# A change to a kernel

A Trainium2 kernel in raw Bass. Each change is traced through the code before it is run; then its result is given, and at the end why.

## The inputs

The reference program's inputs, by name, type and shape:

~~~text
L0_attn_x: float32 [4, 512, 256]
L0_attn_pre_norm_w: float32 [256]
L0_attn_w_a: float32 [256, 256]
L0_attn_w_i: float32 [256, 256]
L0_attn_w_v: float32 [256, 256]
L0_attn_out_proj_w: float32 [256, 256]
L0_attn_decay_bias: float32 [256]
L0_attn_ffn_norm_w: float32 [256]
L0_attn_w_gate_up: float32 [256, 2048]
L0_attn_w_down: float32 [1024, 256]
L0_ffn_w_router: float32 [256, 8]
L0_ffn_w_fc: float32 [8, 256, 256]
L0_ffn_w_proj: float32 [8, 256, 256]
~~~

## The kernel

This version passes the check below. Parts that the changes do not touch are left out, as marked.

~~~python
import concourse.bass as bass
from concourse import mybir
from contextlib import ExitStack
ALU = mybir.AluOpType
ACT = mybir.ActivationFunctionType
F32 = mybir.dt.float32
F32R = mybir.dt.float32r
F16 = mybir.dt.float16
BF16 = mybir.dt.bfloat16
I32 = mybir.dt.int32
U32 = mybir.dt.uint32
AX = mybir.AxisListType
P = 128
SCAN = 64
LN_EPS = 1e-5
RMS_EPS = 1e-6
# ... lines 17 to 19 left out
KB = 1024
class Chain:
    def __init__(self, eng, sem):
        self.eng, self.sem, self.n = eng, sem, 0
    def step(self, ins):
        ins.then_inc(self.sem, 1)
        self.n += 1
        self.eng.wait_ge(self.sem, self.n)
def recurrent_moe_block(nc, x, pre_norm_w, w_a, w_i, w_v, out_proj_w, decay_bias, ffn_norm_w,
                        w_gate_up, w_down, w_router, w_fc, w_proj, out):
    B, S, D = x.shape
    E = w_router.shape[1]
    FF = w_down.shape[0]
    K = D // P
    J = S // P
    T = B * J
    M = FF // P
    TOP = 2
    XG = 4
    YB = 4
    N = T * P
    ROW = D + E
    NB = (TOP * T * P - E) // P + E
    assert D == 256 and S == 512 and K == 2 and J == 4 and B == 4 and M == 8 and E == 8 and NB == 39
    x_t = x.rearrange("b (j p) d -> b p j d", p=P)
    out_t = out.rearrange("b (j p) d -> b p j d", p=P)
    xh_dram = nc.dram_tensor("xh_dram", [N + P, ROW], F32, kind="Internal").ap()
    xh_t = xh_dram[0:N, 0:D].rearrange("(b j p) d -> b p j d", p=P, j=J)
    acc_dram = [nc.dram_tensor(f"acc{u}_dram", [N + P, D], F32, kind="Internal").ap() for u in range(2)]
    acc_t = [a[0:N].rearrange("(b j p) d -> b p j d", p=P, j=J) for a in acc_dram]
    with ExitStack() as ctx:
        def sem(name):
            return ctx.enter_context(nc.semaphore(name))
        ROOM = 212000
        arena = ctx.enter_context(nc.sbuf_tensor("arena", [P, ROOM // 4], F32))
        ORIGIN = nc.sbuf_base - ROOM
        top = [0]
        def room(size):
            at = top[0]
            top[0] = (at + size + 31) // 32 * 32
            assert top[0] <= ROOM, top[0]
            return at
        SIZE = {F32: 4, F32R: 4, F16: 2, BF16: 2, I32: 4, U32: 4}
        def put(name, shape, dt=F32, at=None):
            size = SIZE[dt]
            for n in shape[1:]:
                size *= n
            at = room(size) if at is None else at
            return nc.alloc_sbuf_tensor_at(name, shape, dt, offset=ORIGIN + at)
        pre_w, ffn_w, bias = put("pre_w", [P, K]), put("ffn_w", [P, K]), put("bias", [P, K])
# ... lines 70 to 80 stand in the diff
        Wr_two = put("Wr_two", [P, K, 2, E], F32R)
        stats, mv = put("stats", [P, T, 6]), put("mv", [P, T, 2])
        tv, rn1, nb1, negm = put("tv", [P, T]), put("rn1", [P, T]), put("nb1", [P, T]), put("negm", [P, T])
        q, q2, qt = put("q", [P, T]), put("q2", [P, T]), put("qt", [P, T])
        prob = put("prob", [P, TOP, T])
        gather_u = put("gather_u", [P, NB + 1], U32)
        expert_u = put("expert_u", [P, NB + 1], I32)
        one_of = put("one_of", [P, NB + 1, E])
        picks, p_slot = put("picks", [P, 2, E]), put("p_slot", [P, 4])
        w_tok = put("w_tok", [P, T, E])
        ssq, sn, rn2 = put("ssq", [P, T]), put("sn", [P, T]), put("rn2", [P, T])
        def halves(name, shape, hi, lo):
            return put(name + "_hi", shape, F32R, hi), put(name + "_lo", shape, F32R, lo), put(name + "_raw", shape, F32, lo)
        Wgu = halves("Wgu", [P, K, 2 * FF], room(16 * KB), room(16 * KB))
        Wd = halves("Wd", [P, M, D], room(8 * KB), room(8 * KB))
        Wfc_hi_at, Wfc_lo_at = room(16 * KB), room(16 * KB)
        Wfc = halves("Wfc", [P, E, K, D], Wfc_hi_at, Wfc_lo_at)
        Wpj_hi_at, Wpj_lo_at = room(16 * KB), room(16 * KB)
        Wpj = halves("Wpj", [P, E, K, D], Wpj_hi_at, Wpj_lo_at)
        Waiv_at = Wpj_lo_at
        Waiv = halves("Waiv", [P, K, 3 * D], Waiv_at, Waiv_at + 6 * KB)
        Wo = put("Wo", [P, K, D])
# ... lines 103 to 107 left out
        X = [put(f"X{b}", [P, J, D]) for b in range(B)]
# ... lines 109 to 120 left out
        moe_at = room(20 * KB - 256)
        at_lane = put("at_lane", [P, TOP * T, P], F16, moe_at)
        zero = put("zero", [P, ROW], F32, moe_at)
        id_block = put("id_block", [P, TOP * T, NB + 1], F16, moe_at + 8 * KB)
        h2_first = put("h2_first", [P, J, D], F32, moe_at + 8 * KB + 2560)
        junk_first = put("junk_first", [P, J, D], BF16, moe_at + 8 * KB + 2560)
        over = [moe_at + 12 * KB + 2560]
        def small(name, shape, dt=F32):
            size = SIZE[dt]
            for n in shape[1:]:
                size *= n
            at = over[0]
            over[0] = (at + size + 31) // 32 * 32
            return put(name, shape, dt, at)
        logit, lg2, tmp = small("logit", [P, T, E]), small("lg2", [P, T, E]), small("tmp", [P, T, E])
        best, first = small("best", [P, TOP, T]), small("first", [P, TOP, T])
        picked = put("picked", [P, TOP, T, E], F32, over[0] - 4 * T * E * 2 - 4 * T * TOP * 2)
        mask = small("mask", [P, TOP, T, E])
        both = small("both", [P, E, T], BF16)
        gap = small("gap", [P, T])
        upto, slot = small("upto", [P, E, T]), small("slot", [P, E, T])
# ... lines 142 to 153 stand in the diff
        xg = [small(f"xg{u}", [P, ROW]) for u in range(XG)]
        xgT = [(small(f"xgT{u}_hi", [P, K, P], F32R), small(f"xgT{u}_lo", [P, K, P], F32R)) for u in range(2)]
        act_e = [small(f"act_e{u}", [P, D]) for u in range(2)]
        aT = [(small(f"aT{u}_hi", [P, K, P], F32R), small(f"aT{u}_lo", [P, K, P], F32R)) for u in range(2)]
        yb = [small(f"yb{u}", [P, D]) for u in range(YB)]
        assert over[0] <= moe_at + 20 * KB - 256
        h2 = [h2_first] + [put("h2", [P, J, D], F32, cum_at)] * (B - 1)
        junk = [junk_first] + [put("junk", [P, J, D], BF16, cum_at)] * (B - 1)
        ps = ctx.enter_context(nc.psum_tensor("ps", [P, 8, 512], F32))
        x_loaded = [sem(f"x_loaded{b}") for b in range(B)]
        x_half = [sem(f"x_half{h}") for h in range(2)]
        pre_loaded, small_loaded = sem("pre_loaded"), sem("small_loaded")
        router_loaded, wo_loaded = sem("router_loaded"), sem("wo_loaded")
        consts_ready = sem("consts_ready")
        w_hi, w_lo, w_minus, we_lo = (sem("w_hi"), sem("w_lo"), sem("w_minus"), sem("we_lo"))
        dve_chain, pool_chain = sem("dve_chain"), sem("pool_chain")
        var_ready, rstd_ready = sem("var_ready"), sem("rstd_ready")
        xh_ready, xh_half = [sem(f"xh_ready{b}") for b in range(B)], sem("xh_half")
# ... lines 172 to 178 stand in the diff
        square_ready, sqrt_ready, signal_ready, rec_ready = (sem("square_ready"), sem("sqrt_ready"),
                                                             sem("signal_ready"), sem("rec_ready"))
        o_done, x1_done, ssq_ready, rn2_ready = sem("o_done"), sem("x1_done"), sem("ssq_ready"), sem("rn2_ready")
        h2_ready, h2T_done, h2T_hi, h2T_split = sem("h2_ready"), sem("h2T_done"), sem("h2T_hi"), sem("h2T_split")
        gap_ready, prob_ready, w_tok_ready, w_tok_stored = (sem("gap_ready"), sem("prob_ready"), sem("w_tok_ready"),
                                                            sem("w_tok_stored"))
        both_ready, count_done, count_taken = sem("both_ready"), sem("count_done"), sem("count_taken")
        block_ready, lane_ready = sem("block_ready"), sem("lane_ready")
        slots_done, routed, experts_ready = sem("slots_done"), sem("routed"), sem("experts_ready")
        g_done, u_done, sg_ready, gu_ready = sem("g_done"), sem("u_done"), sem("sg_ready"), sem("gu_ready")
        gu_hi, gu_split, down_done, down_added = sem("gu_hi"), sem("gu_split"), sem("down_done"), sem("down_added")
        down_half = sem("down_half")
        acc_added = [sem(f"acc_added{b}") for b in range(B)]
        xg_loaded = [sem(f"xg_loaded{u}") for u in range(XG)]
        t1_done, xg_hi, xg_split = sem("t1_done"), sem("xg_hi"), sem("xg_split")
        fc_done, relu_done, act_ready = sem("fc_done"), sem("relu_done"), sem("act_ready")
        t2_done, a_hi, a_split = sem("t2_done"), sem("a_hi"), sem("a_split")
        pj_done, p_ready, y_ready = sem("pj_done"), sem("p_ready"), sem("y_ready")
        y_added = [sem(f"y_added{u}") for u in range(2)]
        out_ready, out_stored = sem("out_ready"), sem("out_stored")
        def rows(w):
# ... lines 200 to 240 left out
        assert blocks_of(LAST)[-1] == NB - 1
# ... lines 242 to 259 left out
        def _(sp):
# ... lines 261 to 278 left out
            sp.dma_start(xh_dram[N:N + P], zero[:, :]).then_inc(zero_stored, 16)
            sp.dma_start(acc_dram[0][N:N + P], zero[:, 0:D]).then_inc(zero_stored, 16)
            sp.dma_start(acc_dram[1].rearrange("(n p) d -> p n d", p=P),
                         zero[:, None, 0:D].to_broadcast([P, T + 1, D])).then_inc(zero_stored, 16)
            sp.dma_start(acc_dram[0][0:N], x.rearrange("b s d -> (b s) d")).then_inc(x_copied, 16)
            sp.wait_ge(w_tok_ready, 1)
            sp.dma_start(xh_dram[0:N, D:ROW].rearrange("(t p) e -> p t e", p=P), w_tok[:, :, :]).then_inc(w_tok_stored, 16)
# ... lines 286 to 301 left out
        def _(pe):
# ... lines 303 to 318 left out
            def logits(c):
# ... lines 320 to 322 left out
                for j in range(J):
                    t = J * c + j
                    for k in range(K):
                        rows_hi, rows_lo = (hT[c][h][:, k, j * P:(j + 1) * P] for h in range(2))
                        product(ps[:, LOGIT, t * 2 * E:(t + 1) * 2 * E], rows_hi,
                                Wr_two[:, k, :, :].rearrange("p h e -> p (h e)"), k == 0, False, True)
                        last = product(ps[:, LOGIT, t * 2 * E:t * 2 * E + E], rows_lo, Wr_two[:, k, 0, :],
                                       False, k == K - 1, True)
                last.then_inc(logit_done, 1)
            def aiv(b, n):
                what, r = n // 2, n % 2
                if n == 0:
                    pe.wait_ge(hT_hi, K * (b + 1))
                p = 6 * b + n - 5
                if p >= 0:
                    pe.wait_ge(*rec_taken(p // 6, p % 6))
                col = what * D + r * P
                for m, (l, h) in enumerate(((0, 0), (1, 0), (0, 1))):
                    if b == 0 and m == 0 and r == 0:
                        pe.wait_ge(w_hi, what + 1)
                    if b == 0 and m == 1 and r == 0:
                        pe.wait_ge(w_lo, what + 1)
                    if n == 0 and m == 2:
                        pe.wait_ge(hT_split, K * (b + 1))
                    for k in range(K):
                        last = product(ps[:, rec_bank(b, n), :], Waiv[l][:, k, col:col + P], hT[b][h][:, k, :],
                                       m + k == 0, m == 2 and k == K - 1)
                last.then_inc(aiv_done, 1)
# ... lines 351 to 376 left out
            def count():
                pe.wait_ge(both_ready, 1)
                bothv = both[:, :, :].rearrange("p e t -> p (e t)")
                nc.tensor.matmul(ps[:, 7, 0:E * T], before[:, :], bothv, start=True, stop=True)
                nc.tensor.matmul(ps[:, 7, E * T:2 * E * T], ones_bf[:, :], bothv, start=True, stop=True).then_inc(count_done, 1)
            def slots():
                pe.wait_ge(gu_ready, 3)
                for k in range(TOP):
                    pe.wait_ge(block_ready, k + 1)
                    pe.wait_ge(lane_ready, 2 * k + 2)
                    for n in range(k * T, (k + 1) * T):
                        last = nc.tensor.matmul(ps[:, 6, 0:NB + 1], at_lane[:, n, :], id_block[:, n, :],
                                                start=n == 0, stop=n == TOP * T - 1)
                last.then_inc(slots_done, 1)
            def gate_up(d, side, part=None):
                b, m = divmod(d, M)
                if side == 0 and part in (None, 0):
# ... lines 394 to 403 left out
                    if d == LAST + 2:
                        pe.wait_ge(a_split, NB)
# ... lines 406 to 410 left out
                if side == 1 and part in (None, 0):
# ... lines 412 to 419 left out
                lo, hi = (0, len(steps)) if part is None else (3 * part, 3 * part + 3)
                for n in range(lo, hi):
                    l, h, k = steps[n]
                    last = product(ps[:, gu_bank(d) + side, :], Wgu[l][:, k, col:col + P], h2T[b % 2][h][:, k, :],
                                   n == 0, n == len(steps) - 1, part is not None)
                if hi == len(steps):
                    last.then_inc(g_done if side == 0 else u_done, 1)
            def gate_up_half(side, h):
# ... lines 428 to 430 left out
                if side == 0 and h == 1:
                    pe.wait_ge(y_ready, NB)
                cols = slice(h * S // 2, (h + 1) * S // 2)
# ... lines 434 to 456 left out
                    last.then_inc(down_done, 1)
                elif d == B * M - 1:
                    last.then_inc(down_half, 1)
            pe.wait_ge(consts_ready, 1)
            keep_clock(40, 7)
            transpose_x(0)
            keep_clock(12, 7)
            aiv(0, 0)
            aiv(0, 1)
            aiv(0, 2)
            aiv(0, 3)
            logits(0)
            transpose_x(1)
            aiv(0, 4)
            aiv(0, 5)
            transpose_x(2)
            aiv(1, 0)
            logits(1)
            aiv(1, 1)
            transpose_x(3)
            aiv(1, 2)
# ... lines 478 to 486 stand in the diff
                aiv(2, n)
            transpose_h2(0, 0)
            transpose_h2(0, 1)
            for n in range(5):
                aiv(3, n)
            for d in range(FIRST):
                if d != 2:
                    gate_up(d, 0)
                    gate_up(d, 1)
                if d == 1:
                    aiv(3, 5)
                    gate_up(2, 0)
                    gate_up(2, 1)
                if d == SLOTS:
                    slots()
                if d:
                    down(d - 1)
                if d == PROJECT_1:
                    output_projection(1, 0)
                    output_projection(1, 1)
                if d == TURN_1:
# ... lines 508 to 512 left out
            def load_experts(i):
                n = min(XG, NB - i)
                regs = sets[i // XG % 2][:n]
                pe.reg_load(regs, expert_u[0:1, i:i + n])
                for v, reg in enumerate(regs):
                    expert[i + v] = pe.snap(reg, min_val=0, max_val=E - 1)
# ... lines 519 to 528 left out
            def expert_in(i):
                if i < NB:
# ... lines 531 to 536 left out
                if 0 <= i - 2 < NB:
# ... lines 538 to 545 left out
            def expert_out(i):
                if 0 <= i - 1 < NB:
# ... lines 548 to 551 left out
                if i < NB:
# ... lines 553 to 561 left out
            for d in range(FIRST, B * M):
                if d <= LAST:
                    mine = blocks_of(d)
                    for v, i in enumerate(mine):
# ... lines 566 to 579 left out
                else:
                    if d == LAST + 1:
                        expert_in(NB)
                        gate_up(d, 0)
                        expert_out(NB)
                        gate_up(d, 1)
                        expert_in(NB + 1)
# ... lines 587 to 611 left out
        def _(act):
# ... lines 613 to 643 left out
            def split_h(c):
                act.wait_ge(xT_done, c + 1)
                if c == 3:
                    act.wait_ge(aiv_done, 6)
                for k in range(K):
                    A.activation(hT[c][0][:, k, :], ps[:, TX + k, :], ACT.Copy).then_inc(hT_hi, 1)
# ... lines 650 to 690 left out
            def probabilities():
                act.wait_ge(gap_ready, 1)
                for k, sign in enumerate((1.0, -1.0)):
                    A.activation(prob[:, k, :], gap[:, :], ACT.Sigmoid, scale=sign).then_inc(prob_ready, 1)
# ... lines 695 to 699 left out
            def gate_half(h):
# ... lines 701 to 703 left out
                half = slice(h * S // 2, (h + 1) * S // 2)
                A.activation(gu[d % 2][:, half], ps[:, half_bank(h), 0:S // 2], ACT.Silu).then_inc(sg_ready, 1)
            def split_gu_half(h):
# ... lines 707 to 709 left out
                half = slice(h * S // 2, (h + 1) * S // 2)
                A.activation(guT[d % 2][0][:, half], gu[d % 2][:, half], ACT.Copy).then_inc(gu_hi, 1)
# ... lines 712 to 743 left out
            act.wait_ge(consts_ready, 1)
# ... lines 745 to 749 left out
            split_h(0)
# ... lines 751 to 760 left out
            split_h(1)
# ... lines 762 to 766 left out
            split_h(2)
            store_xh(3)
            split_h(3)
# ... lines 770 to 823 left out
            for d in range(FIRST, B * M):
# ... lines 825 to 840 left out
                else:
                    if d == LAST + 1:
                        split_gu(d - 1)
                        block_y(NB - 2)
                        block_middle(NB - 1)
                    if d < B * M - 1:
                        gate(d)
                        if d == LAST + 1:
                            block_y(NB - 1)
# ... lines 850 to 864 left out
        def _(dve):
            chain = Chain(dve, dve_chain)
            V = nc.vector
            def statistics(c, h=None):
# ... lines 869 to 873 left out
                for t in range(first, end):
                    last = V.bn_aggr(mv[:, t, :], stats[:, t, :])
                chain.step(last)
                V.tensor_scalar(negm[:, first:end], mv[:, first:end, 0], -1.0, None, ALU.mult)
                V.tensor_scalar(tv[:, first:end], mv[:, first:end, 1], 1.0 + RMS_EPS,
                                LN_EPS * RMS_EPS, ALU.mult, ALU.add).then_inc(var_ready, 1)
            def normalise_first(h):
                dve.wait_ge(rstd_ready, h + 1)
                t = 2 * h + 1
                V.tensor_scalar(X[0][:, t, :], X[0][:, t, :], mv[:, t, 0:1], rn1[:, t:t + 1],
                                ALU.subtract, ALU.mult).then_inc(xh_half, 1)
            def normalise_x(c):
                dve.wait_ge(rstd_ready, c + 2)
                for j in range(J):
                    t = J * c + j
                    last = V.tensor_scalar(X[c][:, j, :], X[c][:, j, :], mv[:, t, 0:1], rn1[:, t:t + 1],
                                           ALU.subtract, ALU.mult)
                last.then_inc(xh_ready[c], 1)
            def split_h(c):
                for k in range(K):
                    dve.wait_ge(hT_hi, K * c + k + 1)
                    V.tensor_tensor(hT[c][1][:, k, :], ps[:, TX + k, :], hT[c][0][:, k, :].bitcast(F32),
                                    ALU.subtract).then_inc(hT_split, 1)
            def split_router():
# ... lines 898 to 908 stand in the diff
                V.tensor_tensor(gi[b][:, r, :], gi[b][:, r, :], ps[:, rec_bank(b, 4 + r), :], ALU.mult).then_inc(iv_ready, 1)
            def signal(b, r):
                dve.wait_ge(sqrt_ready, K * b + r + 1)
                dve.wait_ge(iv_ready, K * b + r + 1)
                V.scalar_tensor_tensor(out=gi[b][:, r, :], in0=gain[b][:, r, :], scalar=GAIN_MIN, in1=gi[b][:, r, :],
                                       op0=ALU.max, op1=ALU.mult).then_inc(signal_ready, 1)
            def cumulate(b, r):
                dve.wait_ge(square_ready, K * b + r + 1)
                dve.wait_ge(signal_ready, K * b + r + 1)
                if b >= 2:
                    dve.wait_ge(h2T_done, K * b)
                chain.step(V.tensor_scalar(dec[b][:, r, :], dec[b][:, r, :], DECAY_MIN, None, ALU.max))
                chain.step(V.tensor_tensor_scan(cum[:, r, :], restart[:, :], dec[b][:, r, :], 0.0, ALU.max, ALU.mult))
            def recur(b, r):
                chain.step(V.scalar_tensor_tensor(out=gi[b][:, r, :], in0=cum[:, r, :], scalar=1.0, in1=gi[b][:, r, :],
                                                  op0=ALU.min, op1=ALU.mult))
                V.tensor_tensor_scan(dec[b][:, r, :], dec[b][:, r, :], gi[b][:, r, :], 0.0,
                                     ALU.mult, ALU.add).then_inc(rec_ready, 1)
            def add_residual(b, side):
                dve.wait_ge(q_ready, 1)
                dve.wait_ge(xh_stored[b], 16)
                dve.wait_ge(o_done, 2 * b + side + 1)
                for j in (2 * side, 2 * side + 1):
                    V.scalar_tensor_tensor(out=X[b][:, j, :], in0=X[b][:, j, :], scalar=q[:, J * b + j:J * b + j + 1],
                                           in1=ps[:, aside(b) + side, (j % 2) * D:(j % 2 + 1) * D],
                                           op0=ALU.mult, op1=ALU.add).then_inc(x1_done, 1)
            def split_h2(b):
                for k in range(K):
                    dve.wait_ge(h2T_hi, K * b + k + 1)
                    V.scalar_tensor_tensor(out=h2T[b % 2][1][:, k, :], in0=ps[:, aside(b) + k, :], scalar=ffn_w[:, k:k + 1],
                                           in1=h2T[b % 2][0][:, k, :].bitcast(F32), op0=ALU.mult,
                                           op1=ALU.subtract).then_inc(h2T_split, 1)
            def take_logits():
                dve.wait_ge(logit_done, B)
                two = ps[:, LOGIT, 0:2 * T * E].rearrange("p (t h e) -> p t h e", h=2, e=E)
                chain.step(V.tensor_copy(logit[:, :, :], two[:, :, 1, :]))
                V.tensor_tensor(logit[:, :, :], logit[:, :, :], two[:, :, 0, :], ALU.add).then_inc(logit_copied, 1)
            def top_two():
                dve.wait_ge(logit_copied, 1)
                te = [P, T, E]
                rank_te = rank8[:, None, :].to_broadcast(te)
                work = logit
                for k in range(TOP):
                    chain.step(V.tensor_reduce(best[:, k, :], work[:, :, :], AX.X, ALU.max))
                    chain.step(V.tensor_tensor(tmp[:, :, :], work[:, :, :], best[:, k, :, None].to_broadcast(te),
                                               ALU.is_equal))
                    chain.step(V.tensor_tensor(tmp[:, :, :], tmp[:, :, :], rank_te, ALU.mult))
                    chain.step(V.tensor_reduce(first[:, k, :], tmp[:, :, :], AX.X, ALU.max))
                    chain.step(V.tensor_tensor(mask[:, k, :, :], rank_te, first[:, k, :, None].to_broadcast(te),
                                               ALU.is_equal))
                    if k == 0:
                        chain.step(V.scalar_tensor_tensor(out=lg2[:, :, :], in0=mask[:, 0, :, :], scalar=LOW,
                                                          in1=logit[:, :, :], op0=ALU.mult, op1=ALU.add))
                        work = lg2
                V.tensor_tensor(both[:, :, :].rearrange("p e t -> p t e"), mask[:, 0, :, :], mask[:, 1, :, :],
                                ALU.add).then_inc(both_ready, 1)
                dve.wait_ge(q_ready, 1)
                chain.step(V.tensor_tensor(gap[:, :], best[:, 0, :], best[:, 1, :], ALU.subtract))
                V.tensor_tensor(gap[:, :], gap[:, :], q[:, :], ALU.mult).then_inc(gap_ready, 1)
            def take_counts():
                dve.wait_ge(count_done, 1)
                flat = "p e t -> p (e t)"
                before_ps, count_ps = ps[:, 7, 0:E * T], ps[:, 7, E * T:2 * E * T]
                chain.step(V.tensor_tensor_scan(upto[:, :, :].rearrange(flat), ones[:, :], count_ps, 0.0,
                                                ALU.mult, ALU.add))
                chain.step(V.tensor_tensor(upto[:, :, :].rearrange(flat), upto[:, :, :].rearrange(flat), count_ps,
                                           ALU.subtract))
                V.tensor_tensor(slot[:, :, :].rearrange(flat), upto[:, :, :].rearrange(flat), before_ps, ALU.add)
                ins = V.tensor_reduce(cnt_e[:, :], count_ps.rearrange("p (e t) -> p e t", t=T), AX.X, ALU.add)
                ins.then_inc(count_taken, 1)
            def place_tokens():
                dve.wait_ge(count_taken, 1)
                chain.step(V.tensor_scalar(cnt_i[:, :], cnt_e[:, :], float(P - 1), None, ALU.add))
                chain.step(V.tensor_scalar(nblk_i[:, :], cnt_i[:, :], 7, None, ALU.logical_shift_right))
                chain.step(V.tensor_copy(nblk[:, :], nblk_i[:, :]))
                chain.step(V.tensor_tensor_scan(blk_end[:, :], ones[:, 0:E], nblk[:, :], 0.0, ALU.mult, ALU.add))
                chain.step(V.tensor_tensor(shift[:, :], blk_end[:, :], nblk[:, :], ALU.subtract))
                chain.step(V.scalar_tensor_tensor(out=shift[:, :], in0=shift[:, :], scalar=float(P),
                                                  in1=upto[:, :, 0], op0=ALU.mult, op1=ALU.subtract))
                chain.step(V.tensor_tensor(slot[:, :, :], slot[:, :, :], shift[:, :, None].to_broadcast([P, E, T]),
                                           ALU.add))
                for k in range(TOP):
                    last = V.tensor_tensor(picked[:, k, :, :], mask[:, k, :, :],
                                           slot[:, :, :].rearrange("p e t -> p t e"), ALU.mult)
# ... lines 993 to 1017 stand in the diff
                                           lane[:, 0:NB + 1, None].to_broadcast(be), ALU.is_le))
                chain.step(V.tensor_reduce(expert_f[:, :], past[:, :, :], AX.X, ALU.add))
                V.tensor_scalar(expert_u[:, :], expert_f[:, :], float(E - 1), None, ALU.min)
# ... lines 1021 to 1036 stand in the diff
                                           ALU.mult))
                V.scalar_tensor_tensor(out=gather_u[:, :], in0=ps[:, 6, 0:NB + 1], scalar=float(N), in1=row_of[:, :],
                                       op0=ALU.add, op1=ALU.add).then_inc(routed, 1)
            def weights_lo(n):
                dve.wait_ge(w_hi, n + 1)
                hi, lo, raw = pieces[n][1]
                V.tensor_tensor(lo, raw, hi.bitcast(F32), ALU.subtract).then_inc(we_lo, 1)
            def up(d):
                dve.wait_ge(sg_ready, d + 1)
                dve.wait_ge(u_done, d + 1)
                V.tensor_tensor(gu[d % 2][:, :], gu[d % 2][:, :], ps[:, gu_bank(d) + 1, :],
                                ALU.mult).then_inc(gu_ready, 1)
            def split_gu(d):
                dve.wait_ge(gu_hi, d + 1)
                V.tensor_tensor(guT[d % 2][1][:, :], gu[d % 2][:, :], guT[d % 2][0][:, :].bitcast(F32),
                                ALU.subtract).then_inc(gu_split, 1)
            def up_half(h):
                d = B * M - 1
                dve.wait_ge(sg_ready, d + 1 + h)
                dve.wait_ge(u_done, d + 1 + h)
                half = slice(h * S // 2, (h + 1) * S // 2)
                V.tensor_tensor(gu[d % 2][:, half], gu[d % 2][:, half], ps[:, half_bank(h) + 1, 0:S // 2],
                                ALU.mult).then_inc(gu_ready, 1)
            def split_gu_half(h):
                d = B * M - 1
                dve.wait_ge(gu_hi, d + 1 + h)
                half = slice(h * S // 2, (h + 1) * S // 2)
                V.tensor_tensor(guT[d % 2][1][:, half], gu[d % 2][:, half], guT[d % 2][0][:, half].bitcast(F32),
                                ALU.subtract).then_inc(gu_split, 1)
            def take_down(b):
                dve.wait_ge(h2_ready, b + 1)
                dve.wait_ge(down_done, M * (b + 1))
                for side in range(2):
                    two = X[b][:, 2 * side:2 * side + 2, :].rearrange("p j d -> p (j d)")
                    last = V.tensor_tensor(two, two, ps[:, DOWN + side, :], ALU.add)
                last.then_inc(down_added, 1)
            def add_down(b):
                dve.wait_ge(acc_added[b], 32)
                for side in range(2):
                    dve.wait_ge(*((down_half, 1) if side == 0 else (down_done, M * (b + 1))))
                    two = X[b][:, 2 * side:2 * side + 2, :].rearrange("p j d -> p (j d)")
                    V.tensor_tensor(two, two, ps[:, DOWN + side, :], ALU.add).then_inc(out_ready, 1)
            def block_weight(i):
# ... lines 1080 to 1082 left out
                if i >= 4:
                    dve.wait_ge(y_ready, i - 3)
                V.scalar_tensor_tensor(out=picks[:, i % 2, :], in0=xg[i % XG][:, D:ROW], scalar=1.0,
                                       in1=one_of[:, i, :], op0=ALU.mult, op1=ALU.mult,
                                       accum_out=p_slot[:, i % 4:i % 4 + 1]).then_inc(p_ready, 1)
            flat = "p k n -> p (k n)"
            def block_in(i):
                dve.wait_ge(xg_hi, i + 1)
                V.tensor_tensor(xgT[i % 2][1][:, :, :].rearrange(flat), ps[:, T1, 0:D],
                                xgT[i % 2][0][:, :, :].rearrange(flat).bitcast(F32), ALU.subtract).then_inc(xg_split, 1)
            def block_square(i):
                dve.wait_ge(relu_done, i + 1)
                V.tensor_tensor(act_e[i % 2][:, :], ps[:, FC, 0:D], act_e[i % 2][:, :], ALU.mult).then_inc(act_ready, 1)
            def block_middle(i):
                dve.wait_ge(a_hi, i + 1)
                V.tensor_tensor(aT[i % 2][1][:, :, :].rearrange(flat), ps[:, T2, 0:D],
                                aT[i % 2][0][:, :, :].rearrange(flat).bitcast(F32), ALU.subtract).then_inc(a_split, 1)
            statistics(0, 0)
            statistics(0, 1)
            normalise_first(0)
            normalise_first(1)
            statistics(1)
# ... lines 1105 to 1131 stand in the diff
            weights_lo(3)
            gated_value(1, 0)
            gated_value(1, 1)
            take_counts()
            place_tokens()
            signal(1, 0)
            signal(1, 1)
            weights_lo(4)
            dve.wait_ge(small_loaded, 32)
            split_h2(0)
            gated_value(2, 0)
            gated_value(2, 1)
            blocks(0)
            blocks(1)
# ... lines 1146 to 1152 stand in the diff
            lanes(2)
            split_gu(0)
            up(1)
            lanes(3)
            split_gu(1)
            cumulate(1, 0)
            recur(1, 0)
            up(2)
            experts()
            split_gu(2)
            cumulate(1, 1)
            up(3)
            block_list()
            recur(1, 1)
            split_gu(3)
            up(4)
            signal(2, 0)
            split_gu(4)
            add_residual(1, 0)
            add_residual(1, 1)
            signal(2, 1)
            signal(3, 0)
# ... lines 1175 to 1187 left out
            for d in range(FIRST, B * M):
# ... lines 1189 to 1209 left out
                else:
                    if d == LAST + 1:
                        split_gu(d - 1)
                        block_middle(NB - 1)
# ... lines 1214 to 1223 left out
                    take_down(b - 1)
                if d in PROJECT or d in TURN:
                    i = block_after(d)
                    block_in(i)
                    block_middle(i - 1)
                    if d in PROJECT:
                        add_residual(PROJECT[d], 0)
                    block_square(i)
                    block_weight(i)
                    if d in TURN:
                        split_h2(TURN[d])
            add_down(B - 1)
        @block.gpsimd
        def _(pool):
            chain = Chain(pool, pool_chain)
            G = nc.gpsimd
            G.memset(ident[:, :], 0.0)
            G.memset(before[:, :], 1.0)
            G.memset(ones_bf[:, :], 1.0)
            G.memset(one[:, :], 1.0)
            G.memset(half[:, :], 0.5)
# ... lines 1245 to 1252 stand in the diff
            chain.step(G.affine_select(out=ident[:, :], in_=ident[:, :], compare_op=ALU.not_equal, fill=1.0, base=0,
# ... lines 1254 to 1271 stand in the diff
                chain.step(G.tensor_tensor(raw, raw, pre_w[:, :, None].to_broadcast([P, K, D]), ALU.mult))
                G.tensor_tensor(lo, raw, hi.bitcast(F32), ALU.subtract).then_inc(w_lo, 1)
            def weights_whole(n):
                pool.wait_ge(w_minus, n - BY_DMA[0] + 1)
                pool.dma_start(pieces[n][1][1], pieces[n][0].bitcast(F32R), accum_op=ALU.add).then_inc(w_whole[n], 16)
            def gather(i):
                if i >= XG:
                    pool.wait_ge(t1_done, i - XG + 1)
                    pool.wait_ge(p_ready, i - XG + 1)
                pool.indirect_dma_start(out=xg[i % XG][:, :], out_offset=None, in_=xh_dram,
                                        in_offset=bass.IndirectOffsetOnAxis(ap=gather_u[:, i:i + 1], axis=0)
                                        ).then_inc(xg_loaded[i % XG], 16)
            def scatter(i):
                pool.wait_ge(y_ready, i + 1)
                if i >= 2:
                    pool.wait_ge(*added(i - 2))
                pool.indirect_dma_start(out=acc_dram[i % 2], in_=yb[i % YB][:, :], in_offset=None, compute_op=ALU.add,
                                        out_offset=bass.IndirectOffsetOnAxis(ap=gather_u[:, i:i + 1], axis=0)
                                        ).then_inc(y_added[i % 2], 16)
            def add_sum(u, b):
                pool.dma_start(X[b][:, :, :], acc_t[u][b], accum_op=ALU.add).then_inc(acc_added[b], 16)
            root_x(1, slice(0, 2))
            root_x(2, slice(2, 4))
            gates_lo(0)
            gates_lo(1)
            root_x(3, slice(J, 2 * J))
            root_x(4, slice(2 * J, 3 * J))
            gates_lo(2)
# ... lines 1300 to 1305 stand in the diff
            for c in range(B):
                pool.wait_ge(xh_stored[c], 16)
            pool.wait_ge(w_tok_stored, 16)
            pool.wait_ge(zero_stored, 48)
            for i in range(XG):
                gather(i)
            weights_whole(10)
            root_h2(1)
            pool.wait_ge(x_copied, 16)
            for d in range(FIRST, LAST + 1):
                for v, i in enumerate(blocks_of(d)):
                    if i + XG < NB:
                        gather(i + XG)
                    if i >= 3:
                        scatter(i - 3)
                    if v == 0 and d - 1 in PROJECT:
                        root_h2(PROJECT[d - 1])
                if d in PROJECT or d in TURN:
                    i = block_after(d)
                    if i + XG < NB:
                        gather(i + XG)
                    if i >= 3:
                        scatter(i - 3)
            for i in range(NB - 3, NB):
                scatter(i)
            for i in (NB - 2, NB - 1):
# ... lines 1332 to 1362 left out
~~~

## The check

Each version is built for the chip and then run in the instruction-level simulator with its race detector on. The run must end, and the outputs must be finite and agree with the reference within bounds. A version can fail by a data race, a semaphore race, a deadlock, NaN or inf, wrong values, a read of memory that it has not written, or a refusal by the build. The simulator fills memory that was never written with NaN and refuses most reads of bytes that still belong to an earlier tile. The race detector takes semaphore waits and drains, with what follows from them, as order. Queue order serves between TensorE's matmuls and transposes, except in the row-tile case below; on another engine it does not order a compute instruction's write after an earlier compute instruction's read, whatever the distance. It also counts as data races, when nothing orders them, two engines on one PSUM bank and 32-partition quadrant, reads included; two matmuls from different row tiles of one tiling mode into one bank and quadrant; and two Pool instructions in which different Q7 cores both read or both write the same 16 partitions, the cores being counted from each operand's start partition. A wait on an engine's compute instruction covers its earlier compute instructions. Most reads of SBUF or PSUM bytes last written under another tensor's name are refused, padding included.

## Change 1, to the kernel above

~~~diff
--- before.py
+++ after.py
@@ -70,11 +70,11 @@
         ident, ones = put("ident", [P, P]), put("ones", [P, P])
         before, ones_bf = put("before", [P, P], BF16), put("ones_bf", [P, P], BF16)
         one = put("one", [P, 1])
-        half, minus_half = put("half", [P, T]), put("minus_half", [P, T])
-        lane_i, lane = put("lane_i", [P, P], I32), put("lane", [P, P])
+        half, minus_half, minus_one = put("half", [P, T]), put("minus_half", [P, T]), put("minus_one", [P, T])
+        lane = put("lane", [P, P])
         lane_p, row_of = put("lane_p", [P, 1]), put("row_of", [P, NB + 1])
-        lane16 = put("lane16", [P, P], F16)
-        token_i, token = put("token_i", [P, T], I32), put("token", [P, T])
+        lane16, step16 = put("lane16", [P, P], F16), put("step16", [P, NB + 1], F16)
+        token = put("token", [P, T])
         rank8 = put("rank8", [P, E])
         restart = put("restart", [P, S])
         Wr = put("Wr", [P, K, E])
@@ -142,12 +142,10 @@
         cnt_e, cnt_i = small("cnt_e", [P, E]), small("cnt_i", [P, E], I32)
         nblk_i, nblk = small("nblk_i", [P, E], I32), small("nblk", [P, E])
         blk_end, shift = small("blk_end", [P, E]), small("shift", [P, E])
-        slot_f, slot_i = small("slot_f", [P, TOP * T]), small("slot_i", [P, TOP * T], I32)
-        hi_i, lo_i = small("hi_i", [P, TOP * T], I32), small("lo_i", [P, TOP * T], I32)
+        slot_f = small("slot_f", [P, TOP * T])
         hi_f, lo_f = small("hi_f", [P, TOP * T]), small("lo_f", [P, TOP * T])
         assert over[0] <= moe_at + 20 * KB - 256
         over = [Wpj_lo_at + 12 * KB]
-        at_block = small("at_block", [P, TOP * T, NB + 1], F16)
         past, expert_f = small("past", [P, NB + 1, E]), small("expert_f", [P, NB + 1])
         assert over[0] <= Wpj_lo_at + 16 * KB
         over = [moe_at]
@@ -172,7 +170,7 @@
         xh_stored = [sem(f"xh_stored{b}") for b in range(B)]
         xT_done, hT_hi, hT_split, wr_hi, wr_split = sem("xT_done"), sem("hT_hi"), sem("hT_split"), sem("wr_hi"), sem("wr_split")
         logit_done, logit_copied = sem("logit_done"), sem("logit_copied")
-        q2_ready, q_ready = sem("q2_ready"), sem("q_ready")
+        tables_ready, q_ready = sem("tables_ready"), sem("q_ready")
         zero_row, zero_stored = sem("zero_row"), sem("zero_stored")
         x_copied = sem("x_copied")
         aiv_done, a_ready, ig_ready, iv_ready = sem("aiv_done"), sem("a_ready"), sem("ig_ready"), sem("iv_ready")
@@ -478,9 +476,9 @@
             logits(2)
             aiv(1, 3)
             logits(3)
+            aiv(1, 4)
             output_projection(0, 0)
             output_projection(0, 1)
-            aiv(1, 4)
             aiv(1, 5)
             count()
             for n in range(6):
@@ -898,11 +896,6 @@
                 dve.wait_ge(wr_hi, 1)
                 V.tensor_tensor(Wr_two[:, :, 1, :], Wr[:, :, :], Wr_two[:, :, 0, :].bitcast(F32),
                                 ALU.subtract).then_inc(wr_split, 1)
-            def scales():
-                chain.step(V.tensor_scalar(q2[:, :], mv[:, :, 1], LN_EPS, None, ALU.add))
-                chain.step(V.reciprocal(qt[:, :], q2[:, :]))
-                chain.step(V.tensor_tensor(qt[:, :], qt[:, :], mv[:, :, 1], ALU.mult))
-                V.tensor_scalar(q2[:, :], qt[:, :], RMS_EPS, None, ALU.add).then_inc(q2_ready, 1)
             def gated_value(b, r):
                 dve.wait_ge(ig_ready, K * b + r + 1)
                 dve.wait_ge(aiv_done, 6 * b + 5 + r)
@@ -993,25 +986,20 @@
                 chain.step(last)
                 chain.step(V.tensor_reduce(slot_f[:, :], picked[:, :, :, :].rearrange("p k t e -> p (k t) e"),
                                            AX.X, ALU.add))
-                chain.step(V.tensor_copy(slot_i[:, :], slot_f[:, :]))
-                V.tensor_scalar(hi_i[:, :], slot_i[:, :], 7, None, ALU.logical_shift_right)
-                chain.step(V.tensor_scalar(lo_i[:, :], slot_i[:, :], P - 1, None, ALU.bitwise_and))
-                V.tensor_copy(hi_f[:, :], hi_i[:, :])
-                chain.step(V.tensor_copy(lo_f[:, :], lo_i[:, :]))
+                chain.step(V.tensor_scalar(lo_f[:, :], slot_f[:, :], float(P), None, ALU.subtract))
+                chain.step(V.tensor_tensor(hi_f[:, :], slot_f[:, :], lo_f[:, :], ALU.subtract))
             def blocks(k):
-                tb = [P, T, NB + 1]
-                mine = slice(k * T, (k + 1) * T)
-                chain.step(V.tensor_tensor(at_block[:, mine, :], lane16[:, None, 0:NB + 1].to_broadcast(tb),
-                                           hi_f[:, mine, None].to_broadcast(tb), ALU.is_equal))
-                V.tensor_tensor(id_block[:, mine, :], at_block[:, mine, :],
-                                token[:, :, None].to_broadcast(tb), ALU.mult).then_inc(block_ready, 1)
+                for n in range(k * T, (k + 1) * T):
+                    last = V.tensor_scalar(id_block[:, n, :], step16[:, :], hi_f[:, n:n + 1], token[:, n % T:n % T + 1],
+                                           ALU.is_equal, ALU.mult)
+                last.then_inc(block_ready, 1)
             def lanes(part):
                 if part == 0:
                     dve.wait_ge(zero_stored, 48)
                 n = TOP * T // 4
-                mine = slice(part * n, (part + 1) * n)
-                V.tensor_tensor(at_lane[:, mine, :], lane16[:, None, :].to_broadcast([P, n, P]),
-                                lo_f[:, mine, None].to_broadcast([P, n, P]), ALU.is_equal).then_inc(lane_ready, 1)
+                for m in range(part * n, (part + 1) * n):
+                    last = V.tensor_scalar(at_lane[:, m, :], lane16[:, :], lo_f[:, m:m + 1], None, ALU.is_equal)
+                last.then_inc(lane_ready, 1)
             def experts():
                 be = [P, NB + 1, E]
                 chain.step(V.tensor_tensor(past[:, :, :], blk_end[:, None, :].to_broadcast(be),
@@ -1021,16 +1009,6 @@
                 V.tensor_scalar(one_of[:, :, 0], past[:, :, 0], -1.0, 1.0, ALU.mult, ALU.add)
                 V.tensor_tensor(one_of[:, :, 1:E], past[:, :, 0:E - 1], past[:, :, 1:E],
                                 ALU.subtract).then_inc(experts_ready, 1)
-            def token_weights():
-                dve.wait_ge(prob_ready, TOP)
-                for k in range(TOP):
-                    last = V.tensor_tensor(prob[:, k, :], prob[:, k, :], q2[:, :], ALU.mult)
-                chain.step(last)
-                te = [P, T, E]
-                V.tensor_tensor(tmp[:, :, :], mask[:, 0, :, :], prob[:, 0, :, None].to_broadcast(te), ALU.mult)
-                chain.step(V.tensor_tensor(lg2[:, :, :], mask[:, 1, :, :], prob[:, 1, :, None].to_broadcast(te),
-                                           ALU.mult))
-                V.tensor_tensor(w_tok[:, :, :], tmp[:, :, :], lg2[:, :, :], ALU.add).then_inc(w_tok_ready, 1)
             def block_list():
                 dve.wait_ge(slots_done, 1)
                 chain.step(V.tensor_scalar(row_of[:, :], ps[:, 6, 0:NB + 1], 0.0, lane_p[:, 0:1], ALU.is_equal,
@@ -1105,27 +1083,21 @@
             split_h(0)
             split_router()
             statistics(2)
-            dve.wait_ge(consts_ready, 1)
-            V.tensor_copy(lane16[:, :], lane_i[:, :])
-            V.tensor_copy(token[:, :], token_i[:, :])
-            chain.step(V.tensor_copy(lane[:, :], lane_i[:, :]))
-            V.tensor_scalar(lane_p[:, :], token[:, 0:1], float(N), None, ALU.add)
-            chain.step(V.tensor_scalar(rank8[:, :], lane[:, 0:E], -1.0, float(E), ALU.mult, ALU.add))
             statistics(3)
             normalise_x(2)
             gated_value(0, 0)
             split_h(1)
             gated_value(0, 1)
-            scales()
             signal(0, 0)
             signal(0, 1)
             split_h(2)
             cumulate(0, 0)
             recur(0, 0)
+            split_h(3)
             cumulate(0, 1)
-            split_h(3)
             recur(0, 1)
             take_logits()
+            dve.wait_ge(tables_ready, 1)
             top_two()
             add_residual(0, 0)
             add_residual(0, 1)
@@ -1146,7 +1118,6 @@
             weights_lo(5)
             gated_value(3, 0)
             lanes(0)
-            token_weights()
             lanes(1)
             up(0)
             gated_value(3, 1)
@@ -1245,8 +1216,7 @@
             G.memset(minus_half[:, :], -0.5)
             G.memset(ones[:, :], 1.0)
             G.memset(restart[:, :], 0.0)
-            G.iota(lane_i[:, :], pattern=[[1, P]], base=0, channel_multiplier=0)
-            chain.step(G.iota(token_i[:, :], pattern=[[P, T]], base=-N, channel_multiplier=1))
+            chain.step(G.memset(minus_one[:, :], -1.0))
             G.affine_select(out=before[:, :], in_=before[:, :], compare_op=ALU.is_gt, fill=0.0, base=0,
                             pattern=[[1, P]], channel_multiplier=-1)
             G.memset(restart[:, 0:S:SCAN], 1.0 / DECAY_MIN)
@@ -1254,18 +1224,39 @@
                                        pattern=[[-1, P]], channel_multiplier=1))
             pool.sem_inc(consts_ready, 1)
             G.memset(zero[:, :], 0.0).then_inc(zero_row, 1)
+            G.iota(token[:, :], pattern=[[P, T]], base=-N, channel_multiplier=1, allow_small_or_imprecise_dtypes=True)
+            G.iota(lane_p[:, :], pattern=[[0, 1]], base=0, channel_multiplier=1, allow_small_or_imprecise_dtypes=True)
+            G.iota(rank8[:, :], pattern=[[-1, E]], base=E, channel_multiplier=0, allow_small_or_imprecise_dtypes=True)
+            G.iota(step16[:, :], pattern=[[P, NB + 1]], base=0, channel_multiplier=0, allow_small_or_imprecise_dtypes=True)
+            G.iota(lane16[:, :], pattern=[[1, P]], base=0, channel_multiplier=0, allow_small_or_imprecise_dtypes=True)
+            G.iota(lane[:, :], pattern=[[1, P]], base=0, channel_multiplier=0, allow_small_or_imprecise_dtypes=True
+                   ).then_inc(tables_ready, 1)
             def root_x(n, mine):
                 pool.wait_ge(var_ready, n)
                 chain.step(G.tensor_tensor(rn1[:, mine], tv[:, mine], minus_half[:, mine], ALU.pow))
                 G.tensor_tensor(nb1[:, mine], rn1[:, mine], negm[:, mine], ALU.mult).then_inc(rstd_ready, 1)
             def root_q():
-                pool.wait_ge(q2_ready, 1)
+                pool.wait_ge(var_ready, B + 1)
+                chain.step(G.tensor_scalar(q2[:, :], mv[:, :, 1], 1.0, LN_EPS, ALU.mult, ALU.add))
+                chain.step(G.tensor_tensor(qt[:, :], q2[:, :], minus_one[:, :], ALU.pow))
+                chain.step(G.tensor_tensor(qt[:, :], qt[:, :], mv[:, :, 1], ALU.mult))
+                chain.step(G.tensor_scalar(q2[:, :], qt[:, :], 1.0, RMS_EPS, ALU.mult, ALU.add))
                 G.tensor_tensor(q[:, :], q2[:, :], half[:, :], ALU.pow).then_inc(q_ready, 1)
             def root_h2(b):
                 pool.wait_ge(ssq_ready, b + 1)
                 mine = slice(J * b, J * (b + 1))
                 chain.step(G.tensor_scalar(sn[:, mine], ssq[:, mine], 1.0 / D, RMS_EPS, ALU.mult, ALU.add))
                 G.tensor_tensor(rn2[:, mine], sn[:, mine], minus_half[:, mine], ALU.pow).then_inc(rn2_ready, 1)
+            def token_weights():
+                pool.wait_ge(prob_ready, TOP)
+                for k in range(TOP):
+                    last = G.tensor_tensor(prob[:, k, :], prob[:, k, :], q2[:, :], ALU.mult)
+                chain.step(last)
+                te = [P, T, E]
+                G.tensor_tensor(tmp[:, :, :], mask[:, 0, :, :], prob[:, 0, :, None].to_broadcast(te), ALU.mult)
+                chain.step(G.tensor_tensor(lg2[:, :, :], mask[:, 1, :, :], prob[:, 1, :, None].to_broadcast(te),
+                                           ALU.mult))
+                G.tensor_tensor(w_tok[:, :, :], tmp[:, :, :], lg2[:, :, :], ALU.add).then_inc(w_tok_ready, 1)
             def gates_lo(n):
                 pool.wait_ge(w_hi, n + 1)
                 hi, lo, raw = pieces[n][1]
@@ -1300,6 +1291,7 @@
             root_x(5, slice(3 * J, 4 * J))
             root_q()
             root_h2(0)
+            token_weights()
             for n in range(6, 10):
                 weights_whole(n)
             pool.wait_ge(routed, 1)
~~~

### Trace

1. The diff by hunk.
 - Tables: `minus_one` and `step16` (F16, 40 columns) are added; `lane_i` and `token_i` go.
 - Temporaries: `slot_i`, `hi_i`, `lo_i`, `at_block` go.
 - Semaphores: `q2_ready` becomes `tables_ready`.
 - PE: `aiv(1, 4)` moves ahead of `output_projection(0, *)`.
 - DVE `scales` goes; its work enters Pool `root_q`.
 - `place_tokens`: new arithmetic for `lo_f` and `hi_f`.
 - `blocks` and `lanes`: one `tensor_scalar` per column n instead of broadcasts.
 - DVE `token_weights` goes; Pool gets it after `root_h2(0)`.
 - DVE order: table copies go, `split_h(3)` moves ahead of `cumulate(0, 1)`, a wait on `tables_ready` precedes `top_two()`.
 - Pool start: a chained memset, then six iotas.

2. Who writes the tables before their first read? Pool writes `token`, `lane_p`, `rank8`, `step16`, `lane16`, `lane` under those names, and the last iota carries `.then_inc(tables_ready, 1)`. A wait on an engine's compute instruction covers its earlier compute instructions. DVE runs `dve.wait_ge(tables_ready, 1)` before `top_two()`, the first reader of `rank8`; `blocks`, `lanes`, `experts`, `block_list` follow on DVE. The old `consts_ready` wait covered `ones` and `restart`; Pool's increment of `tables_ready` comes later on Pool, but `cumulate(0, 0)` reads `restart` before that wait. It first waits on `square_ready` and `signal_ready`, and ACT runs `act.wait_ge(consts_ready, 1)` before its listed work, so the order passes through ACT. Closed.

3. Are the table values exact? `token` at partition p, column t is p + 128t - 2048, from -2048 to -1: exact in F16 after `id_block`. `step16` holds 0, 128, ..., 39*128 = 4992, multiples of 128, exact in F16. `lane_p` is p, as token[:, 0] + N was. `rank8` is 8 - e, as before. `tensor_scalar` in `blocks` takes two [P, 1] scalars, both F32, which meets the Trainium skill's vector-engine rule that two such scalars share a dtype.

4. `root_q`. It waits `var_ready` at B + 1 = 5; statistics increments are (0,0), (0,1), 1, 2, 3, five in all, each after `bn_aggr`, so `mv` is complete. Each step is chained: 1/(var+eps) by pow -1, times var, plus RMS_EPS, then pow 0.5. `minus_one` was chained at the start. The values equal the old `scales`. Closed by the chain.

5. `aiv(1, 4)`: p = 6 + 4 - 5 = 5, so it waits on `rec_taken(0, 5)`. The DVE product that takes bank (0, 5) is `gated_value(0, 1)`, which stands well before `add_residual(0, 0)`. The definitions of `rec_taken` and the banks are left out, so nothing further can be shown. `split_h(3)` earlier on DVE needs `hT_hi`, from ACT after `xT_done` 4 and `aiv_done` 6; no printed line makes those wait on `cumulate(0, 1)`.

6. `place_tokens`, the new lines:
 `V.tensor_scalar(lo_f[:, :], slot_f[:, :], float(P), None, ALU.subtract)`
 `V.tensor_tensor(hi_f[:, :], slot_f[:, :], lo_f[:, :], ALU.subtract)`
 The old code had hi = slot >> 7 and lo = slot & 127. The new `blocks` compares `hi_f` to `step16`, multiples of 128, so `hi_f` should be 128 times the block. By hand:
 - slot 5: lo = -123, hi = 5 + 123 = 128.
 - slot 128: lo = 0, hi = 128.
 - slot 700: lo = 572, hi = 128. The old pair was block 5, lane 60.
 - slot 4900: lo = 4772, hi = 128.
 So `hi_f` is 128 for every token, and `lo_f` lies in 0..127 only for slots 128 to 255.

7. What follows in `slots()`? `id_block` carries the token value only in column 1. `at_lane` has a one only for tokens with slot 128..255. The matmul sums 32 products into `ps[:, 6, 0:NB + 1]`; column 1 is right and every other column is 0. `block_list` then marks zeros with `row_of` = lane_p, and `gather_u` = 0 + 2048 + p: the spare rows of zeros. Does any index leave bounds? No: rows run to N + 127 and the DRAM tensors have N + P rows. Values in column 1 remain distinct, since slots are distinct and a block serves one expert, of which a token's two picks differ. So nothing faults, and no NaN arises: `zero` was stored to those rows.

8. Effect on the output. At most one block of 39 gathers real tokens. All routed assignments in the other blocks, up to 4096 - 128, gather zeros, and their expert output multiplied by zero weights is added to spare rows. The routed-expert contribution is missing from almost all tokens in `out`. That holds for every schedule.

9. Pool `token_weights`. `prob_ready` 2 comes after `gap_ready`, which DVE raises after `mask`, `tmp` and `lg2` work in `top_two`. `q2` and `prob` are chained, and the chain step on `lg2` covers the unchained `tmp` write. Operands are SBUF only and start at partition 0, so each core stays on its own 16 partitions.

10. Does `picked` meet these bytes? `lg2` and `tmp` take 512 bytes each, `best` and `first` 128 each; `picked` starts at over[0] - 1024 - 256, exactly at `lg2`, and spans `lg2` and `tmp`. DVE writes and reads `picked` in `place_tokens`, after `gap_ready`. Formerly one DVE order, chained, covered this. Now Pool writes `tmp` after `prob_ready` and `ssq_ready` 1. Whether these follow `place_tokens` depends on where ACT calls `probabilities()`: if after `gate(0)`, then g_done, `h2T_split` and DVE `split_h2(0)`, after `place_tokens`, give the order. Those ACT lines are left out, so this race is possible and not shown.

11. Later overlay: `xg` and `yb` reuse the region. Pool gathers after `pool.wait_ge(w_tok_stored, 16)`, which follows `token_weights`. Closed. `lanes(0)` still waits `zero_stored` 48 before overwriting `zero`.

12. Weighing. The unmet-order question of step 10 rests on unseen ACT lines. The arithmetic of step 6 is certain on every schedule, gives finite values and legal indices, and drops nearly all expert output. The forecast is wrong values, with a data race over `picked` as the lesser possibility.

Verdict before the run: it gives wrong values (chance of passing: 2 in 100).

### Result

The version failed with a data race.

~~~text
RaceCondition: Single-core race (core 0)
WRITE(tmp_147) without proper synchronization with prior op READ(picked_150) which is DVE instruction #106, but this WRITE is only synchronized with DVE instructions through #92.
Prior Instruction I-4652 : DVE TensorReduce wait:S[dve_chain]>=39 out=[dt.float32@slot_f_162_set:[[32, 128], [1, 32]]] in=[dt.float32@picked_150_set:[[256, 128], [8, 32], [1, 8]]] op=AluOpType.add axis=AxisListType.X  update:S[dve_chain]++1
Current Instruction I-5527 :  PL TensorTensor wait:S[pool_chain]>=16 out=[dt.float32@tmp_147_set:[[128, 128], [1, 128]]] in=[dt.float32@mask_151_set:[[256, 128], [1, 128]], dt.float32@prob_79_set:[[32, 128], [1, 16], [0, 8]]] op=AluOpType.mult 
~~~

## Trying a fix

Step 10 found it: Pool I-5527 writes `tmp`, synchronized only through DVE #92, while DVE #106, I-4652, reads `picked`. Pool must wait past that read; `block_ready` 1 does. Step 6's separate arithmetic slip would show next, so integer masking must supply `lo_f`.

~~~diff
--- before.py
+++ after.py
@@ -143,5 +143,5 @@
         nblk_i, nblk = small("nblk_i", [P, E], I32), small("nblk", [P, E])
         blk_end, shift = small("blk_end", [P, E]), small("shift", [P, E])
-        slot_f = small("slot_f", [P, TOP * T])
+        slot_f, slot_i = small("slot_f", [P, TOP * T]), small("slot_i", [P, TOP * T], I32)
         hi_f, lo_f = small("hi_f", [P, TOP * T]), small("lo_f", [P, TOP * T])
         assert over[0] <= moe_at + 20 * KB - 256
@@ -987,5 +987,7 @@
                 chain.step(V.tensor_reduce(slot_f[:, :], picked[:, :, :, :].rearrange("p k t e -> p (k t) e"),
                                            AX.X, ALU.add))
-                chain.step(V.tensor_scalar(lo_f[:, :], slot_f[:, :], float(P), None, ALU.subtract))
+                chain.step(V.tensor_copy(slot_i[:, :], slot_f[:, :]))
+                chain.step(V.tensor_scalar(slot_i[:, :], slot_i[:, :], P - 1, None, ALU.bitwise_and))
+                chain.step(V.tensor_copy(lo_f[:, :], slot_i[:, :]))
                 chain.step(V.tensor_tensor(hi_f[:, :], slot_f[:, :], lo_f[:, :], ALU.subtract))
             def blocks(k):
@@ -1250,4 +1252,5 @@
             def token_weights():
                 pool.wait_ge(prob_ready, TOP)
+                pool.wait_ge(block_ready, 1)
                 for k in range(TOP):
                     last = G.tensor_tensor(prob[:, k, :], prob[:, k, :], q2[:, :], ALU.mult)
~~~

`blocks(0)` follows the chained read of `picked`, so the new wait orders both Pool writes. The old token weights also followed `blocks(0)`, hence a deadlock is unlikely. Slot 700 now gives lane 60 and `hi_f` 640, matching `step16`. `slot_i` takes 128 bytes where three integer tiles fitted before. The left-out `rec_taken` and bank lines behind the moved `aiv(1, 4)` remain the main risk. Chance of passing: 86 in 100.

The patched version passed the check.

The pass confirms the two repairs together; neither was run alone, and that the arithmetic slip "would show next" stays untested. The patched version was not run on a chip. The patch cures both faults. The wait at the head of `token_weights` also holds the `prob` products and the later `weights_whole(6)` until `blocks(0)` is done; just before the write of `tmp` would serve too. The work stays on Pool.

## Why change 1 failed

Before the change DVE itself ran `token_weights`, after the chain waits of `place_tokens`, so its writes could not meet the reads of `picked`. The rule comes from the check, and the Trainium skill's architecture page agrees: engines run in parallel and only semaphores order them, so unsynced access to the same memory is a real hazard. A chip could get wrong slot sums or weights; not run.

The trace in hindsight. Step 10 found the exact overlay and the order that it needs, then called the race "possible and not shown", and step 12 ranked it below the arithmetic. The printed lines gave order only as far as `gap_ready`, which precedes `place_tokens`. `root_h2(0)` waits on `ssq_ready`; the printed `add_residual(0, 0)` and `add_residual(0, 1)` stand directly after `top_two()`, so that path did not visibly reach `place_tokens` either. With the ACT lines left out, step 10 could not settle this; the error was to let an order that no printed line gives count against the race.

Step 12 also weighed certainty of effect without asking which check fires first. Values are compared with the reference only at the end, while this run was reported as a race.

The arithmetic of steps 6 and 7 recounts correctly. Step 8's "up to 4096 - 128" is the wrong way round: block 1 holds at most 128 of the 4096 assignments, so at least 3968 gather zeros. The arithmetic slip is in the failing version, whose output never came to a comparison, and the patched version does not have it.

To carry over. When a function moves to another engine, list every overlay of the buffers it reads or writes. For each conflicting access that another engine makes to those bytes, find the waits, direct or through a third engine, that put it before or after the function's own access. A race in mid-run is met before wrong values at the output.
